# A change to a kernel

A Trainium2 kernel in raw Bass for eight cores. Each change is traced through the code before it is run; then its result is given, and at the end why.

## The inputs

The reference program's inputs, by name, type and shape, before any split over the cores:

~~~text
L0_attn_a_x: float32 [8, 2048, 1024]
L0_attn_a_Wq: float32 [1024, 1024]
L0_attn_a_Wk: float32 [1024, 1024]
L0_attn_a_Wv: float32 [1024, 1024]
L0_attn_b_norm1_w: float32 [1024]
L0_attn_b_Wq: float32 [1024, 1024]
L0_attn_b_Wk: float32 [1024, 1024]
L0_attn_b_Wv: float32 [1024, 1024]
L0_attn_b_beta_w: float32 [1024, 1]
L0_attn_b_beta_b: float32 [1]
L0_attn_b_Wo: float32 [1024, 1024]
L0_attn_b_alpha_logit: float32 [1024]
L0_attn_b_norm2_w: float32 [1024]
L0_attn_b_w_gate: float32 [1024, 2048]
L0_attn_b_w_up: float32 [1024, 2048]
L0_attn_b_w_down: float32 [2048, 1024]
L0_ffn_w_router: float32 [1024]
L0_ffn_W1: float32 [1024, 4096]
L0_ffn_b1: float32 [4096]
L0_ffn_W2: float32 [4096, 1024]
L0_ffn_b2: float32 [1024]
~~~

## The kernel

This version passes the check below. Parts that the changes do not touch are left out, as marked.

~~~python
import numpy as np
import ml_dtypes
from contextlib import ExitStack
import concourse.bass as bass
import concourse.mybir as mybir
from concourse.bass_utils import run_bass_kernel_spmd
F32 = mybir.dt.float32
BF16 = mybir.dt.bfloat16
I32 = mybir.dt.int32
AF = mybir.ActivationFunctionType
ALU = mybir.AluOpType
AX = mybir.AxisListType.X
BF = ml_dtypes.bfloat16
P = 128
B = 8
T = 2048
D = 1024
HID = 2048
FF = 4096
GAMMA = 0.96875
C2 = 256
NT = T // P
ND = D // P
NDC = T // C2
SELW = D + 4
DVE_STATS = (0, 4)
NGRP = 2 * NT
NUNIT = 4 * NT
NSLOT = 8
NPE = 7
def build_consts():
    c = {}
    c['ident16'] = np.eye(P, dtype=np.float32).astype(BF)
    c['ident32'] = np.eye(P, dtype=np.float32)
    c['ones32'] = np.ones((P, P), dtype=np.float32)
    jj = np.arange(P)[:, None]
    ii = np.arange(P)[None, :]
    c['mask_jle'] = (jj <= ii).astype(np.float32).astype(BF)
    c['mask_gt'] = (jj > ii).astype(np.float32).astype(BF)
    c['mask_jlt'] = (jj < ii).astype(np.float32).astype(BF)
    c['ones16'] = np.ones((P, 1), dtype=np.float32).astype(BF)
    tok = np.arange(P)[:, None] + P * np.arange(NT)[None, :]
    c['tokid'] = tok.astype(np.float32)
    c['nlater'] = (T - 1 - tok).astype(np.float32)
# ... lines 45 to 47 left out
    c['eps_rms'] = np.full((P, 1), 1e-06, dtype=np.float32)
    mean_scale = [-1.0 if bi in DVE_STATS else -32.0 for bi in range(B)]
    c['mean_scale'] = np.tile(np.array(mean_scale, dtype=np.float32), (P, 1))
    return c
SIGNALS = [
# ... lines 53 to 72 left out
    [('a_owntr', 16), ('ab_dgmm', 4)],
    [('a_ownev', 16), ('ab_ssv', 1)],
    [('a_qmm', 16), ('ab_P0', 1)],
    [('a_qev', 16), ('ab_wos', 1)],
    [('a_stat', 32), ('ab_pmm', 64)],
    [('a_coef', 32), ('ab_pev', 64)],
    [('a_diag', 112), ('ab_invT', 4)],
    [('a_ymm', 64), ('ab_invTe', 4)],
    [('a_z', 16)],
    [('a_ysum', 16), ('ab_invA', 24)],
    [('a_ytr', 16), ('ab_invAe', 24)],
    [('a_yev', 16), ('ab_invC', 24)],
    [('a_mmm', 8), ('ab_invCe', 24)],
    [('a_scan', 8), ('ab_MT', 1)],
    [('a_prod', 16), ('ab_tmm0', 36)],
    [('a_xadd0', 64), ('ab_wk_ld', 16), ('ab_wd0', 16)],
    [('a_xadd1', 64), ('ab_wo_ld', 16), ('ab_wg1', 16)],
    [('a_xadd2', 64), ('ab_wq_ld', 16), ('ab_wu1', 16)],
    [('a_xadd3', 64)],
# ... lines 92 to 167 left out
class Mem:
    def __init__(self, nc, es):
        self.nc = nc
        self.es = es
    def sb(self, name, shape, dtype):
        return self.es.enter_context(self.nc.sbuf_tensor(name, list(shape), dtype))
    def ps(self, name, shape, dtype=F32):
        return self.es.enter_context(self.nc.psum_tensor(name, list(shape), dtype))
def build_nc():
    consts = build_consts()
    nc = bass.Bass('TRN2', target_bir_lowering=False)
    x_all = nc.dram_tensor('x_all', [B, T, D], F32, kind='ExternalInput').ap()
    wD = {}
    for nm, shape in [('aWq', [D, D]), ('aWk', [D, D]), ('aWv', [D, D]), ('f_router', [1, D]), ('fW1', [D, FF]), ('fb1', [P, FF // P]), ('fW2', [FF, D]), ('fb2', [1, D]), ('b_n1', [P, D // P]), ('bWq', [D, D]), ('bWk', [D, D]), ('bWv', [D, D]), ('b_betaw', [P, D // P]), ('b_betab', [1, 1]), ('bWo', [D, D]), ('b_alpha', [P, D // P]), ('b_n2', [P, D // P]), ('b_gate', [D, HID]), ('b_up', [D, HID]), ('b_down', [HID, D])]:
        wD[nm] = nc.dram_tensor(nm, shape, F32, kind='ExternalInput').ap()
    cD = {}
    for nm, arr in consts.items():
        dt = BF16 if arr.dtype == BF else F32
        cD[nm] = nc.dram_tensor('c_' + nm, list(arr.shape), dt, kind='ExternalInput').ap()
    out = nc.dram_tensor('out', [T, D], F32, kind='ExternalOutput').ap()
    sel_dram = nc.dram_tensor('sel_dram', [T // 2, SELW // 2], F32)
    y_dram = nc.dram_tensor('y_dram', [T, D], F32)
    upd_dram = nc.dram_tensor('upd_dram', [T // 2 + 1, D], F32)
    cD['zrow'] = nc.dram_tensor('c_zrow', [1, D], F32, kind='ExternalInput').ap()
# ... lines 192 to 196 left out
def emit(b, consts, cD, wD, x_all, out, sel_dram, upd_dram, y_dram):
# ... lines 198 to 200 left out
    for line in SIGNALS:
        h = b.es.enter_context(nc.semaphore(line[0][0]))
# ... lines 203 to 206 left out
    def sem(name):
        return handles[name]
    def at(name, count):
        return bases[name] + count
    def total(name):
        return totals[name]
# ... lines 213 to 215 left out
    x_tok = b.sb('x_tok', (P, NT * D), F32)
    cS = {}
    for nm, arr in consts.items():
        dt = BF16 if arr.dtype == BF else F32
        cS[nm] = b.sb('cs_' + nm, arr.shape, dt)
    st = {nm: b.sb('st_' + nm, (P, NT), F32) for nm in ['rstd', 'nmr', 'rstd1']}
    ag2 = b.sb('st_ag2', (P, 2 * NT), F32)
# ... lines 223 to 226 left out
    idx_add = b.sb('idx_add', (P, NT), I32)
    m_flag = b.sb('m_flag', (P, NT), BF16)
    idx_sel = b.sb('idx_sel', (P, 8), I32)
    w_sel = b.sb('w_sel', (P, 8), F32)
    fb1_s = b.sb('fb1_s', (P, FF // P), F32)
    mv = b.sb('a_mv', (P, 2 * B * NT), F32)
    dotw = b.sb('a_dotw', (P, B * NT), F32)
    coef = b.sb('a_coef', (P, B * NT), F32)
    inv4 = b.sb('a_inv4', (P, 4), F32)
    aw8 = b.sb('a_aw8', (P, 2 * B), F32)
    nbias = b.sb('a_nbias', (P, NT), F32)
    orst = b.sb('a_orst', (P, NT), F32)
    onmr = b.sb('a_onmr', (P, NT), F32)
    nmean = b.sb('a_nmean', (P, NT), F32)
    inv8 = b.sb('a_inv8', (P, B * NT), F32)
    sbn = b.sb('a_sbn', (P, 12), F32)
    bn12 = mv[:, 0:12 * NT]
    ab_v8, ab_rec8, ab_sq8 = (dotw[:, k * 2 * NT:(k + 1) * 2 * NT] for k in range(3))
    m_rec, m_score, m_dot, m_a1, m_a2, m_red, m_nb, m_cum = (coef[:, k * NT:(k + 1) * NT] for k in range(8))
    arena = (nc.sbuf_base + 31) // 32 * 32
    def at_kib(name, shape, dtype, kib):
        return nc.alloc_sbuf_tensor_at(name, list(shape), dtype, offset=arena + int(kib * 1024))
# ... lines 249 to 260 left out
    MOD_AT = [dict(xn=0, acc=0, sel_fm=34, w1=50, sel_tok=66, h1q=66, w2=84, sdg=100, cmp=108),
              dict(xn=34, acc=34, sel_fm=0, w1=98, sel_tok=66.25, h1q=66.25, w2=114, sdg=16, cmp=24)]
    MOD_SHAPE = dict(xn=((P, NT * SELW), BF16), acc=((P, 8 * D), F32), sel_fm=((P, ND * D), BF16), w1=((P, ND * D), BF16),
                     sel_tok=((P, 8 * SELW), BF16), h1q=((P, 8 * D), BF16), w2=((P, ND * D), BF16), sdg=((P, T), F32), cmp=((P, 2 * T), BF16))
    mod_buf = [{nm: at_kib(f'm{inv}_{nm}', MOD_SHAPE[nm][0], MOD_SHAPE[nm][1], kib) for nm, kib in MOD_AT[inv].items()} for inv in range(2)]
    def stage_psum(name):
        es_ps = ExitStack()
        pa = [es_ps.enter_context(nc.psum_tensor(f'{name}_a{i}', [P, 512], F32)) for i in range(6)]
        pr = es_ps.enter_context(nc.psum_tensor(f'{name}_r', [P, 1024], F32))
        es_ps.close()
        return pa, pr
    def center_router(v, r_bc):
        v.tensor_reduce(out=m_red[:, 0:1], in_=r_bc[:, :], axis=AX, op=ALU.add)
        v.drain()
        v.tensor_scalar(out=m_red[:, 0:1], in0=m_red[:, 0:1], scalar1=-1.0 / D, scalar2=None, op0=ALU.mult)
        v.drain()
        v.tensor_scalar(out=r_bc[:, :], in0=r_bc[:, :], scalar1=m_red[:, 0:1], scalar2=None, op0=ALU.add)
        v.drain()
    def router_dot_tile(v, inv, tt, i):
        v.scalar_tensor_tensor(out=dot_scrs[inv][i % 2], in0=x_tok[:, tt * D:(tt + 1) * D], scalar=1.0, in1=r_bcs[inv][:, :],
                               op0=ALU.mult, op1=ALU.mult, accum_out=m_dot[:, tt:tt + 1])
        if i % 2 == 1:
            v.drain()
    def emit_attn_a():
# ... lines 285 to 291 left out
        decay = at_kib('decay', (P, T), F32, 100)
        wvs_bc = at_kib('wvs_bc', (P, D), F32, 112)
        ownln = at_kib('ownln', (P, D), BF16, 116)
        ownfm = at_kib('ownfm', (P, D), BF16, 118)
        y16 = at_kib('y16', (P, D), BF16, 120)
        scr_v = at_kib('scr_v', (P, 2 * D), BF16, 122)
        diag = at_kib('diag', (P, B * P), F32, 126)
        scr_s = at_kib('scr_s', (P, 3 * D), BF16, 130)
# ... lines 300 to 302 left out
        yps = [es_ps.enter_context(nc.psum_tensor(f'yps{i}', [P, D], F32)) for i in range(2)]
        qps = es_ps.enter_context(nc.psum_tensor('qps', [P, D], F32))
        trq = es_ps.enter_context(nc.psum_tensor('trq', [P, D], BF16))
        try_ = es_ps.enter_context(nc.psum_tensor('try', [P, D], BF16))
        es_ps.close()
        es_ps = ExitStack()
        mps = [es_ps.enter_context(nc.psum_tensor(f'mps{i}', [P, T], F32)) for i in range(2)]
        es_ps.close()
        y_fm3 = y_fm[:, :].rearrange('p (dt t) -> p dt t', dt=ND)
        def x_tile(n):
            slot = n % (2 * NSLOT)
            return ring[:, slot * D:(slot + 1) * D]
        def unit_of(n):
            return n // 2
        def z_of(tt):
            return x_tok[:, (NT - 2 + tt % 2) * D:(NT - 1 + tt % 2) * D]
        def diag_no(n):
            return n // B * NPE + n % B + 1
        def ymm_no(u):
            return u // 4 * 4 + u % 4 + 1
        def diag_of(n):
            return diag[:, n % B * P:(n % B + 1) * P]
        @blk.sync
# ... lines 326 to 341 left out
                s.dma_start(out=ring[:, 2 * k * D:2 * (k + 1) * D].rearrange('p (q d) -> p q d', q=2),
                            in_=x_all[bi:bi + 2, tt * P:(tt + 1) * P, :].rearrange('b p d -> p b d')).then_inc(sem(f'a_ld{k}'), 16)
        @blk.gpsimd
        def attn_a_gpsimd(g):
            g.reg_mov(bc_reg, T // 2 - 1)
            g.reg_mov(bc2_reg, T - 1)
            g.reg_mov(bcz_reg, T // 2)
            for nm in consts:
                g.dma_start(out=cS[nm][:, :], in_=cD[nm]).then_inc(sem('ld_c'), 16)
            g.wait_ge(sem('a_wvmm'), at('a_wvmm', 1))
            g.dma_start(out=wq16[:, :].rearrange('p (k n) -> p k n', k=ND),
                        in_=wD['aWq'].rearrange('(k p) n -> p k n', p=P)).then_inc(sem('a_wq'), 16)
            for gi in range(NGRP):
                g.wait_ge(sem('a_coef'), at('a_coef', gi + 1))
                for j in range(4):
                    n = 4 * gi + j
                    if n % B >= NPE:
                        continue
                    if gi >= 2 and j % 2 == 0:
                        g.wait_ge(sem('a_ymm'), at('a_ymm', ymm_no(unit_of(n - B))))
                    g.tensor_scalar(out=diag_of(n), in0=cS['ident32'][:, :], scalar1=coef[:, n:n + 1], scalar2=1.0,
                                    op0=ALU.mult, op1=ALU.mult).then_inc(sem('a_diag'), 1)
            g.wait_ge(sem('a_qmm'), at('a_qmm', NT))
            g.dma_start(out=wk16[:, :].rearrange('p (k n) -> p k n', k=ND),
                        in_=wD['aWk'].rearrange('(k p) n -> p k n', p=P)).then_inc(sem('a_wk'), 16)
            g.wait_ge(sem('a_ytr'), at('a_ytr', NT))
            g.dma_start(out=r_bcs[0][:, :], in_=wD['f_router'][0, :].partition_broadcast(P)).then_inc(sem('v0_ldr'), 16)
            g.dma_start(out=b2_bcs[0][:, :], in_=wD['fb2'][0, :].partition_broadcast(P)).then_inc(sem('v0_ldb2'), 16)
            g.dma_start(out=fb1_s[:, :], in_=wD['fb1']).then_inc(sem('ld_fb1'), 16)
            for i in range(NT):
                c, side = divmod(i, 2)
                tt = c + side * (NT // 2)
# ... lines 374 to 385 left out
        def attn_a_scalar(s):
            def stats(gi):
                js = [j for j in range(4) if 4 * (gi % 2) + j not in DVE_STATS]
                s.drain()
                for q, j in enumerate(js):
                    n = 4 * gi + j
                    u = unit_of(n)
                    s.wait_ge(sem(f'a_ld{u % NSLOT}'), at(f'a_ld{u % NSLOT}', 16 * (u // NSLOT + 1)))
                    s.activation(out=scr_s[:, q * D:(q + 1) * D], in_=x_tile(n), func=AF.Identity, scale=1.0 / (32.0 * D),
                                 accum_out=mv[:, 2 * n:2 * n + 1])
                s.drain()
                for q, j in enumerate(js):
                    n = 4 * gi + j
                    ii = s.activation(out=scr_s[:, q * D:(q + 1) * D], in_=x_tile(n), func=AF.Square, scale=-1.0 / 32.0,
                                      bias=mv[:, 2 * n:2 * n + 1], accum_out=mv[:, 2 * n + 1:2 * n + 2])
                ii.then_inc(sem('a_stat'), 1)
            def own_norm(tt):
                s.wait_ge(sem('a_coef'), at('a_coef', 2 * tt + 1))
                s.activation(out=orst[:, tt:tt + 1], in_=inv8[:, B * tt:B * tt + 1], func=AF.Sqrt)
                s.drain()
                s.activation(out=onmr[:, tt:tt + 1], in_=nmean[:, tt:tt + 1], func=AF.Identity, scale=orst[:, tt:tt + 1])
                s.drain()
                if tt >= 1:
                    s.wait_ge(sem('a_owntr'), at('a_owntr', tt))
                s.activation(out=ownln[:, :], in_=x_tile(B * tt), func=AF.Identity, scale=orst[:, tt:tt + 1],
                             bias=onmr[:, tt:tt + 1]).then_inc(sem('a_ownln'), 1)
            def z_scale(tt):
                n = B * tt + NPE
                s.wait_ge(sem('a_coef'), at('a_coef', 2 * tt + 2))
                if tt >= 2:
                    s.wait_ge(sem('a_ysum'), at('a_ysum', tt - 1))
                s.activation(out=z_of(tt), in_=x_tile(n), func=AF.Identity, scale=coef[:, n:n + 1]).then_inc(sem('a_z'), 1)
            def q_evict(tt):
                s.wait_ge(sem('a_qmm'), at('a_qmm', tt + 1))
                if tt >= NT - 2:
                    s.wait_ge(sem('a_ysum'), at('a_ysum', tt + 1))
                for h in range(2):
                    ii = s.activation(out=x_tok[:, tt * D + h * 512:tt * D + (h + 1) * 512],
                                      in_=qps[:, h * 512:(h + 1) * 512], func=AF.Identity)
                ii.then_inc(sem('a_qev'), 1)
            for k, dt in enumerate((2, 3, 6, 7)):
# ... lines 427 to 430 left out
                ii = s.activation(out=scr_s[:, k % 3 * D:(k % 3 + 1) * D], in_=wv32[:, dt * D:(dt + 1) * D], func=AF.Identity,
                                  accum_out=wvs_col[:, dt:dt + 1])
            ii.then_inc(sem('a_wvsum_s'), 1)
            for tt in range(NT):
# ... lines 435 to 444 left out
            for i in range(NT):
# ... lines 446 to 450 left out
                s.activation(out=scr_s[:, 0:D], in_=x_tok[:, tt * D:(tt + 1) * D], func=AF.Identity, scale=1.0 / (32.0 * D),
                             accum_out=ag2[:, 2 * tt:2 * tt + 1])
                s.drain()
                s.activation(out=scr_s[:, D:2 * D], in_=x_tok[:, tt * D:(tt + 1) * D], func=AF.Square, scale=-1.0 / 32.0,
                             bias=ag2[:, 2 * tt:2 * tt + 1], accum_out=ag2[:, 2 * tt + 1:2 * tt + 2]).then_inc(sem('a_tstat'), 1)
        @blk.tensor
        def attn_a_tensor(t):
            t.wait_ge(sem('ld_c'), at('ld_c', total('ld_c')))
            t.wait_ge(sem('a_wvdiag'), at('a_wvdiag', 1))
            for dt in range(ND):
                ii = t.matmul(qps[:, dt * P:(dt + 1) * P], lhsT=cS['ones32'][:, :], rhs=wvd[:, dt * P:(dt + 1) * P],
                              start=True, stop=True)
            ii.then_inc(sem('a_wvmm'), 1)
            def y_rows(gi):
                tt = gi // 2
                if gi % 2 == 0 and tt >= 2:
                    t.wait_ge(sem('a_ysum'), at('a_ysum', tt - 1))
                for j in range(4):
                    n = 4 * gi + j
                    if n % B >= NPE:
                        continue
                    t.wait_ge(sem('a_diag'), at('a_diag', diag_no(n)))
                    for h in range(2):
                        ii = t.matmul(yps[tt % 2][:, h * 512:(h + 1) * 512], lhsT=diag_of(n),
                                      rhs=x_tile(n)[:, h * 512:(h + 1) * 512], start=(n % B == 0), stop=(n % B == NPE - 1))
                    if j % 2 == 1 or n % B == NPE - 1:
                        ii.then_inc(sem('a_ymm'), 1)
            def own_transpose(tt):
                t.wait_ge(sem('a_ownln'), at('a_ownln', tt + 1))
                if tt >= 1:
                    t.wait_ge(sem('a_ownev'), at('a_ownev', tt))
                for dt in range(ND):
                    ii = t.transpose(out=trq[:, dt * P:(dt + 1) * P], in_=ownln[:, dt * P:(dt + 1) * P],
                                     identity=cS['ident16'][:, :])
                ii.then_inc(sem('a_owntr'), 1)
            def own_project(tt):
                if tt == 0:
                    t.wait_ge(sem('a_wq'), at('a_wq', 16))
                    t.wait_ge(sem('a_coef'), at('a_coef', 1))
                else:
                    t.wait_ge(sem('a_qev'), at('a_qev', tt))
                t.wait_ge(sem('a_ownev'), at('a_ownev', tt + 1))
                for h in range(2):
                    for dt in range(ND):
                        ii = t.matmul(qps[:, h * 512:(h + 1) * 512], lhsT=ownfm[:, dt * P:(dt + 1) * P],
                                      rhs=wq16[:, dt * D + h * 512:dt * D + (h + 1) * 512],
                                      start=(dt == 0), stop=(dt == ND - 1))
                ii.then_inc(sem('a_qmm'), 1)
            def y_transpose(tt):
                t.wait_ge(sem('a_ysum'), at('a_ysum', tt + 1))
                if tt >= 1:
                    t.wait_ge(sem('a_yev'), at('a_yev', tt))
                for dt in range(ND):
                    ii = t.transpose(out=try_[:, dt * P:(dt + 1) * P], in_=y16[:, dt * P:(dt + 1) * P],
                                     identity=cS['ident16'][:, :])
                ii.then_inc(sem('a_ytr'), 1)
            y_rows(0)
# ... lines 508 to 529 left out
        @blk.vector
        def attn_a_vector(v):
            for dt in (0, 1, 4, 5):
                if dt % 2 == 0:
                    v.wait_ge(sem(f'a_wv{dt // 2}'), at(f'a_wv{dt // 2}', 16))
                ii = v.tensor_reduce(out=wvs_col[:, dt:dt + 1], in_=wv32[:, dt * D:(dt + 1) * D], axis=AX, op=ALU.add)
            ii.then_inc(sem('a_wvsum_v'), 1)
            def tiles(gi):
                for j in range(4):
                    n = 4 * gi + j
                    u = unit_of(n)
                    v.wait_ge(sem(f'a_ld{u % NSLOT}'), at(f'a_ld{u % NSLOT}', 16 * (u // NSLOT + 1)))
                    v.scalar_tensor_tensor(out=scr_v[:, j % 2 * D:(j % 2 + 1) * D], in0=x_tile(n), scalar=1.0, in1=wvs_bc[:, :],
                                           op0=ALU.mult, op1=ALU.mult, accum_out=dotw[:, n:n + 1])
                    if 4 * (gi % 2) + j in DVE_STATS:
                        v.bn_stats(sbn[:, 0:6], x_tile(n)[:, 0:512])
                        v.bn_stats(sbn[:, 6:12], x_tile(n)[:, 512:1024])
                    elif j == 1:
                        v.drain()
                        v.bn_aggr(mv[:, 8 * gi:8 * gi + 2], sbn[:, :])
                v.drain()
            def coefs(gi):
                c0 = 4 * gi
                v.wait_ge(sem('a_stat'), at('a_stat', gi + 1))
                v.tensor_scalar(out=inv4[:, 0:4], in0=mv[:, 2 * c0 + 1:2 * c0 + 8:2], scalar1=1e-05, scalar2=None, op0=ALU.add)
                if gi % 2 == 0:
                    tt = gi // 2
                    v.tensor_scalar(out=nmean[:, tt:tt + 1], in0=mv[:, 2 * c0:2 * c0 + 1], scalar1=-1.0, scalar2=None, op0=ALU.mult)
                v.drain()
                v.reciprocal(out=inv8[:, c0:c0 + 4], in_=inv4[:, 0:4])
                v.drain()
                v.tensor_tensor(out=coef[:, c0:c0 + 4], in0=dotw[:, c0:c0 + 4], in1=inv8[:, c0:c0 + 4],
                                op=ALU.mult).then_inc(sem('a_coef'), 1)
                v.drain()
            def mean_term(tt):
                c0 = B * tt
                v.tensor_tensor(out=aw8[:, 0:B], in0=coef[:, c0:c0 + B], in1=cS['mean_scale'][:, :], op=ALU.mult)
                v.drain()
                v.scalar_tensor_tensor(out=aw8[:, B:2 * B], in0=mv[:, 2 * c0:2 * c0 + 16:2], scalar=1.0, in1=aw8[:, 0:B],
                                       op0=ALU.mult, op1=ALU.mult, accum_out=nbias[:, tt:tt + 1])
            def own_evict(tt):
                v.wait_ge(sem('a_owntr'), at('a_owntr', tt + 1))
                if tt >= 1:
                    v.wait_ge(sem('a_qmm'), at('a_qmm', tt))
                v.tensor_copy(ownfm[:, :], trq[:, :]).then_inc(sem('a_ownev'), 1)
            def y_finish(tt):
                v.wait_ge(sem('a_ymm'), at('a_ymm', ymm_no(4 * tt + 3)))
                v.wait_ge(sem('a_z'), at('a_z', tt + 1))
                if tt >= 1:
                    v.wait_ge(sem('a_ytr'), at('a_ytr', tt))
                v.drain()
                for h in range(2):
                    ii = v.scalar_tensor_tensor(out=y16[:, h * 512:(h + 1) * 512], in0=yps[tt % 2][:, h * 512:(h + 1) * 512],
                                                scalar=nbias[:, tt:tt + 1], in1=z_of(tt)[:, h * 512:(h + 1) * 512], op0=ALU.add, op1=ALU.add)
                ii.then_inc(sem('a_ysum'), 1)
            def y_evict(tt):
                v.wait_ge(sem('a_ytr'), at('a_ytr', tt + 1))
                v.tensor_copy(y_fm3[:, :, tt * P:(tt + 1) * P],
                              try_[:, :].rearrange('p (dt t) -> p dt t', dt=ND)).then_inc(sem('a_yev'), 1)
            v.wait_ge(sem('a_wvsum_s'), at('a_wvsum_s', 1))
            v.wait_ge(sem('ld_c'), at('ld_c', total('ld_c')))
            v.drain()
            for dt in range(ND):
                ii = v.tensor_scalar(out=wvd[:, dt * P:(dt + 1) * P], in0=cS['ident32'][:, :], scalar1=wvs_col[:, dt:dt + 1],
                                     scalar2=None, op0=ALU.mult)
            ii.then_inc(sem('a_wvdiag'), 1)
            v.wait_ge(sem('a_wvmm'), at('a_wvmm', 1))
            v.tensor_reduce(out=wvs_mean, in_=qps[:, :], axis=AX, op=ALU.add)
            v.drain()
            v.tensor_scalar(out=wvs_mean, in0=wvs_mean, scalar1=-1.0 / D, scalar2=None, op0=ALU.mult)
            v.drain()
            v.tensor_scalar(out=wvs_bc[:, :], in0=qps[:, :], scalar1=wvs_mean, scalar2=None, op0=ALU.add)
            v.drain()
            for tt in range(NT):
                tiles(2 * tt)
                coefs(2 * tt)
                if tt >= 1:
                    own_evict(tt - 1)
                    y_finish(tt - 1)
                tiles(2 * tt + 1)
                coefs(2 * tt + 1)
                mean_term(tt)
                if tt >= 1:
                    y_evict(tt - 1)
            own_evict(NT - 1)
            y_finish(NT - 1)
            y_evict(NT - 1)
            v.memset(decay[:, :], GAMMA)
            v.drain()
            def router_dot(i):
                c, side = divmod(i, 2)
                tt = c + side * (NT // 2)
                v.wait_ge(sem(f'a_xadd{i % 4}'), at(f'a_xadd{i % 4}', 16 * (i // 4 + 1)))
                router_dot_tile(v, 0, tt, i)
# ... lines 624 to 642 left out
    def bn_tile_hook(v, tt):
        v.drain()
        v.bn_stats(bn12[:, 12 * tt:12 * tt + 6], x_tok[:, tt * D:tt * D + 512])
        v.bn_stats(bn12[:, 12 * tt + 6:12 * tt + 12], x_tok[:, tt * D + 512:(tt + 1) * D])
    bstat = inv8
    ab_beta = bstat[:, 0:NT]
    ab_eb = bstat[:, 16:24]
# ... lines 650 to 667 left out
    def norm_stats(v, j):
        v.wait_ge(sem(f'ab_xin{j}'), at(f'ab_xin{j}', 32))
        for tt in (2 * j, 2 * j + 1):
            v.bn_stats(bn12[:, 12 * tt:12 * tt + 6], x_tok[:, tt * D:tt * D + 512])
            v.bn_stats(bn12[:, 12 * tt + 6:12 * tt + 12], x_tok[:, tt * D + 512:(tt + 1) * D])
    def norm_group_roots(v, g):
        v.drain()
        for tt in range(4 * g, 4 * g + 4):
            v.bn_aggr(ag2[:, 2 * tt:2 * tt + 2], bn12[:, 12 * tt:12 * tt + 12])
        v.drain()
        var4 = ag2[:, 8 * g + 1:8 * g + 8:2]
        v.tensor_scalar(out=ab_v8[:, 8 * g:8 * g + 4], in0=var4, scalar1=1e-05, scalar2=None, op0=ALU.add)
        v.tensor_scalar(out=ab_v8[:, 8 * g + 4:8 * g + 8], in0=var4, scalar1=1.0 + 1e-06, scalar2=1e-11, op0=ALU.mult, op1=ALU.add)
        v.drain()
        v.reciprocal(out=ab_rec8[:, 8 * g:8 * g + 8], in_=ab_v8[:, 8 * g:8 * g + 8]).then_inc(sem('ab_rec'), 1)
    def norm_sqrt(s, g):
        s.wait_ge(sem('ab_rec'), at('ab_rec', g + 1))
        s.activation(out=ab_sq8[:, 8 * g:8 * g + 8], in_=ab_rec8[:, 8 * g:8 * g + 8], func=AF.Sqrt).then_inc(sem('ab_sq'), 1)
    def norm_scales(v, g):
        v.wait_ge(sem('ab_sq'), at('ab_sq', g + 1))
        mean4 = ag2[:, 8 * g:8 * g + 8:2]
        v.tensor_copy(ab_s1[:, 4 * g:4 * g + 4], ab_sq8[:, 8 * g:8 * g + 4])
        v.scalar_tensor_tensor(out=ab_nb[:, 4 * g:4 * g + 4], in0=mean4, scalar=-1.0, in1=ab_sq8[:, 8 * g:8 * g + 4],
                               op0=ALU.mult, op1=ALU.mult)
        v.tensor_copy(asc[:, 4 * g:4 * g + 4], ab_sq8[:, 8 * g + 4:8 * g + 8])
        v.scalar_tensor_tensor(out=bsc[:, 4 * g:4 * g + 4], in0=mean4, scalar=-1.0, in1=ab_sq8[:, 8 * g + 4:8 * g + 8],
                               op0=ALU.mult, op1=ALU.mult).then_inc(sem('ab_asc'), 1)
    def emit_mod(inv):
        V = f'v{inv}_'
        NQ4 = FF // D
        L = mod_buf[inv]
# ... lines 699 to 710 left out
        bc = es_ps.enter_context(nc.psum_tensor(V + 'bc', [P, T], F32))
        rk = es_ps.enter_context(nc.psum_tensor(V + 'rk', [P, 512], F32))
        selps = [es_ps.enter_context(nc.psum_tensor(V + f'selps{i}', [P, D], BF16)) for i in range(2)]
        pos = es_ps.enter_context(nc.psum_tensor(V + 'pos', [P, 512], F32))
        es_ps.close()
        es_ps = ExitStack()
        h1ps = [es_ps.enter_context(nc.psum_tensor(V + f'h1ps{i}', [P, 512], F32)) for i in range(4)]
        h2ps = [es_ps.enter_context(nc.psum_tensor(V + f'h2ps{i}', [P, 512], F32)) for i in range(4)]
        es_ps.close()
        @blk.gpsimd
        def mod_gpsimd(g):
            for tt in range(NT):
                g.wait_ge(sem(V + 'idx'), at(V + 'idx', tt // 4 + 1))
                g.wait_ge(sem(V + 'xn'), at(V + 'xn', tt + 1))
                g.indirect_dma_start(out=selv, out_offset=bass.IndirectOffsetOnAxis(idx_tok[:, tt:tt + 1], axis=0),
                                     in_=xn32[:, tt * SELW // 2:(tt + 1) * SELW // 2], in_offset=None, bounds_check=bc_reg,
                                     oob_is_err=False).then_inc(sem(V + f'scat{tt // 4}'), 16)
            for q in range(1, NQ4):
# ... lines 729 to 784 left out
        def mod_vector(v):
# ... lines 786 to 789 left out
            v.drain()
            v.reciprocal(out=m_rec[:, :], in_=m_rec[:, :]).then_inc(sem(V + 'inv'), 1)
            v.wait_ge(sem(V + 'rstd'), at(V + 'rstd', 1))
            v.drain()
            v.tensor_tensor(out=m_score[:, :], in0=m_dot[:, :], in1=st['rstd'][:, :], op=ALU.mult).then_inc(sem(V + 'score'), 1)
            v.scalar_tensor_tensor(out=st['nmr'][:, :], in0=ag2[:, 0::2], scalar=mean_f, in1=st['rstd'][:, :], op0=ALU.mult, op1=ALU.mult)
            v.tensor_scalar(out=st['rstd1'][:, :], in0=st['rstd'][:, :], scalar1=1.0, scalar2=None, op0=ALU.add).then_inc(sem(V + 'nmr'), 1)
            v.drain()
            for g in range(4):
# ... lines 799 to 802 left out
            def rank_step(J):
                v.wait_ge(sem(V + 'bc'), at(V + 'bc', 4))
                if J >= 2:
                    v.wait_ge(sem(V + 'rks'), at(V + 'rks', J - 1))
                c0 = J % 2 * T
                n = T - (J + 1) * P
                ii = v.scalar_tensor_tensor(out=cmp_[:, c0:c0 + P], in0=bc[:, J * P:(J + 1) * P], scalar=m_score[:, J:J + 1],
                                            in1=cS['mask_jlt'][:, :], op0=ALU.is_le, op1=ALU.mult, accum_out=m_a2[:, J:J + 1])
                if n > 0:
                    ii = v.tensor_scalar(out=cmp_[:, c0 + P:c0 + P + n], in0=bc[:, (J + 1) * P:T], scalar1=m_score[:, J:J + 1],
                                         scalar2=None, op0=ALU.is_le, op1=ALU.add, accum_out=m_a1[:, J:J + 1])
                ii.then_inc(sem(V + 'cmp'), 1)
# ... lines 815 to 830 left out
            def place(g):
                cols = slice(4 * g, 4 * g + 4)
                v.wait_ge(sem(V + 'pos'), at(V + 'pos', g + 1))
                v.drain()
                v.tensor_tensor(out=idx_tok[:, cols], in0=pos[:, cols], in1=m_nb[:, cols], op=ALU.add).then_inc(sem(V + 'idx'), 1)
                if inv == 0:
                    v.scalar_tensor_tensor(out=idx_add[:, cols], in0=pos[:, cols], scalar=1.0, in1=m_flag[:, cols],
                                           op0=ALU.add, op1=ALU.mult).then_inc(sem(V + 'gidx'), 1)
# ... lines 839 to 903 left out
            def positions(g):
                t.wait_ge(sem(V + 'flag'), at(V + 'flag', g + 1))
                t.matmul(pos[:, 4 * g:4 * g + 4], lhsT=cS['mask_jlt'][:, :], rhs=m_flag[:, 4 * g:4 * g + 4], start=True, stop=False)
                t.matmul(pos[:, 4 * g:4 * g + 4], lhsT=cS['ones32'][:, :], rhs=m_cum[:, 4 * g:4 * g + 4],
                         start=False, stop=True).then_inc(sem(V + 'pos'), 1)
# ... lines 909 to 954 left out
    es_mtr.enter_context(nc.psum_tensor('ab_mpad', [P, T], F32))
    mtr = [es_mtr.enter_context(nc.psum_tensor(f'ab_mtr{i}', [P, D], BF16)) for i in range(2)]
    es_mtr.close()
    def m_group_sums(v, lo, hi):
        v.drain()
        for tt in range(lo, hi):
            v.bn_aggr(ag2[:, 2 * tt:2 * tt + 2], bn12[:, 12 * tt:12 * tt + 12])
        v.drain()
        v.tensor_tensor(out=ab_ms[:, lo:hi], in0=ag2[:, 2 * lo:2 * hi:2], in1=ag2[:, 2 * lo:2 * hi:2], op=ALU.mult)
        v.drain()
        v.scalar_tensor_tensor(out=ab_ms[:, lo:hi], in0=ag2[:, 2 * lo + 1:2 * hi:2], scalar=1e-06, in1=ab_ms[:, lo:hi],
                               op0=ALU.add, op1=ALU.add)
        v.drain()
        v.reciprocal(out=ab_ms[:, lo:hi], in_=ab_ms[:, lo:hi]).then_inc(sem('ab_m_ms'), 1)
    def m_group_root(s, lo, hi):
        s.wait_ge(sem('ab_m_ms'), at('ab_m_ms', (8, 12, 14, 15, 16).index(hi) + 1))
        s.activation(out=ab_rstd[:, lo:hi], in_=ab_ms[:, lo:hi], func=AF.Sqrt).then_inc(sem('ab_m_rstd'), 1)
        s.drain()
    def m_normalize(s, tt):
        if tt >= 2:
            s.wait_ge(sem('ab_m_htr'), at('ab_m_htr', tt - 1))
        s.activation(out=m_rot[tt % 2][:, :], in_=x_tok[:, tt * D:(tt + 1) * D], func=AF.Identity,
                     scale=ab_rstd[:, tt:tt + 1]).then_inc(sem('ab_m_hem'), 1)
    def m_transpose(t, tt):
        t.wait_ge(sem('ab_m_hem'), at('ab_m_hem', tt + 1))
        if tt >= 2:
            t.wait_ge(sem('ab_m_hev'), at('ab_m_hev', tt - 1))
        for dt in range(ND):
            ii = t.transpose(out=mtr[tt % 2][:, dt * P:(dt + 1) * P], in_=m_rot[tt % 2][:, dt * P:(dt + 1) * P],
                             identity=cS['ident16'][:, :])
        ii.then_inc(sem('ab_m_htr'), 1)
    def m_evict(v, tt):
        v.wait_ge(sem('ab_m_htr'), at('ab_m_htr', tt + 1))
        v.tensor_tensor(out=xfm16[:, :].rearrange('p (dt t) -> p dt t', dt=ND)[:, :, tt * P:(tt + 1) * P],
                        in0=mtr[tt % 2][:, :].rearrange('p (dt t) -> p dt t', dt=ND),
                        in1=n2w.unsqueeze(2).to_broadcast([P, ND, P]), op=ALU.mult).then_inc(sem('ab_m_hev'), 1)
    def emit_attnb():
        V = 'ab_'
        NSB = 4
# ... lines 994 to 1007 left out
        big = [es_ps.enter_context(nc.psum_tensor(f'ab_big{i}', [P, T], F32)) for i in range(2)]
        es_ps.close()
        es_ps = ExitStack()
        htr = [es_ps.enter_context(nc.psum_tensor(f'ab_ht{i}', [P, D], BF16)) for i in range(2)]
        es_ps.close()
        es_ps = ExitStack()
        bank = [es_ps.enter_context(nc.psum_tensor(f'ab_bank{i}', [P, 512], F32)) for i in range(8)]
        es_ps.close()
        es_ps = ExitStack()
        bank0h = es_ps.enter_context(nc.psum_tensor('ab_bank0h', [P, 512], BF16))
# ... lines 1018 to 1023 left out
        def w_ps(i, h):
            return bank[2 * (i % 2) + h]
        def fm_sb(buf, sb, dt, lo=0, hi=512):
            return buf[:, sb * 4096 + dt * 512 + lo:sb * 4096 + dt * 512 + hi]
        def fm_tile(buf, tt, dt):
            return fm_sb(buf, tt // 4, dt, tt % 4 * P, (tt % 4 + 1) * P)
        def g_tile(I, j):
            if I == 3:
                return gq3[:, j * 512:(j + 1) * 512]
            base = (12 * 2048, 8 * 2048, 12 * 2048)[I]
            return xt16[:, base + j * 512:base + (j + 1) * 512]
        def qk_tile(I, j):
            if I == 3:
                return gq3[:, 8192 + j * 512:8192 + (j + 1) * 512]
            if I == 2 and j >= 5:
                return q_fm[:, (j - 5) * 512:(j - 4) * 512]
            base = (13 * 2048, 10 * 2048, 12 * 2048 + 11 * 512)[I]
            return xt16[:, base + j * 512:base + (j + 1) * 512]
        def tiles_of(I):
            lst = []
            for j in range(4 * I + 4):
                if j < 4 * I + 3:
                    lst.append(('g', I, j))
                lst.append(('q', I, j))
            return lst
        def row_tiles(i):
            I, il = divmod(i, 4)
            if I + 1 >= NSB:
                return []
            lst = tiles_of(I + 1)
            n = len(lst)
            return lst[il * n // 4:(il + 1) * n // 4]
        def tile_no(kind, I, j):
            if kind == 'g':
                return sum(4 * k + 3 for k in range(I)) + j
            return sum(4 * k + 4 for k in range(I)) + j
        M_TILES = {12: ((), (0, 1)), 13: ((2, 3), (4, 5)), 14: ((6, 7), (8, 9)), 15: ((10, 11), (12, 13))}
        M_GROUP = {7: (0, 8), 11: (8, 12), 13: (12, 14), 14: (14, 15), 15: (15, 16)}
        INV = [(g, kind, lev) for g in range(4) for kind, lev in [('T', 0)] + [x for lev in range(1, 7) for x in (('A', lev), ('C', lev))]]
        @blk.gpsimd
        def attn_b_gpsimd(g):
            g.wait_ge(sem(V + 'hem'), at(V + 'hem', 4))
            g.wait_ge(sem(V + 'xst0'), at(V + 'xst0', 16))
            g.dma_start(out=bwo.rearrange('p (k n) -> p k n', k=ND), in_=wD['bWo'].rearrange('(k p) n -> p k n', p=P)).then_inc(sem(V + 'wo_ld'), 16)
            g.wait_ge(sem(V + 'hem'), at(V + 'hem', 8))
            g.wait_ge(sem(V + 'xst1'), at(V + 'xst1', 16))
            g.dma_start(out=bwq.rearrange('p (k n) -> p k n', k=ND), in_=wD['bWq'].rearrange('(k p) n -> p k n', p=P)).then_inc(sem(V + 'wq_ld'), 16)
# ... lines 1071 to 1090 left out
        def attn_b_vector(v):
            def h_evict(tt):
                v.wait_ge(sem(V + 'htr'), at(V + 'htr', tt + 1))
                sb, tl = divmod(tt, 4)
                v.tensor_tensor(out=h_fm[:, sb * 4096:(sb + 1) * 4096].rearrange('p (dt t) -> p dt t', dt=ND)[:, :, tl * P:(tl + 1) * P],
                                in0=htr[tt % 2][:, :].rearrange('p (dt t) -> p dt t', dt=ND),
                                in1=n1w.unsqueeze(2).to_broadcast([P, ND, P]), op=ALU.mult).then_inc(sem(V + 'hev'), 1)
            def norm_group(g):
                norm_stats(v, 2 * g)
                norm_stats(v, 2 * g + 1)
                norm_group_roots(v, g)
                norm_scales(v, g)
# ... lines 1103 to 1140 left out
            v.drain()
            v.tensor_scalar(out=ab_ssm, in0=ab_ss[:, 0:NT], scalar1=1e-24, scalar2=None, op0=ALU.max).then_inc(sem(V + 'ssv'), 1)
            v.drain()
            v.reciprocal(out=ab_q2[:, :], in_=ab_ssm)
# ... lines 1145 to 1153 left out
            for g, kind, lev in INV:
                cols = slice(g * 512, (g + 1) * 512)
                k = 6 * g + lev
                if kind == 'T':
                    v.wait_ge(sem(V + 'invT'), at(V + 'invT', g + 1))
                    v.tensor_copy(inv_pt, bank0h[:, :])
                    v.tensor_tensor(out=inv_mt[:, cols].rearrange('p (q t) -> p q t', q=4), in0=bank0h[:, :].rearrange('p (q t) -> p q t', q=4),
                                    in1=cS['ident16'][:, :].unsqueeze(1).to_broadcast([P, 4, P]), op=ALU.add).then_inc(sem(V + 'invTe'), 1)
                elif kind == 'A':
                    v.wait_ge(sem(V + 'invA'), at(V + 'invA', k))
# ... lines 1164 to 1192 left out
            def o_add(i):
                v.wait_ge(sem(V + 'xl'), at(V + 'xl', i + 1))
                v.wait_ge(sem(V + 'omm'), at(V + 'omm', i + 1))
                for h in range(2):
                    lo = i * D + h * 512
                    ii = v.tensor_tensor(out=x_tok[:, lo:lo + 512], in0=o_ps[h][:, :], in1=x_tok[:, lo:lo + 512], op=ALU.add)
                ii.then_inc(sem(V + 'oev'), 1)
                bn_tile_hook(v, i)
                if i in M_GROUP:
                    m_group_sums(v, *M_GROUP[i])
# ... lines 1203 to 1226 left out
            def h_tile(tt):
                if tt % 4 == 0:
                    s.wait_ge(sem(V + 'asc'), at(V + 'asc', tt // 4 + 1))
                if tt >= 2:
                    s.wait_ge(sem(V + 'htr'), at(V + 'htr', tt - 1))
                s.activation(out=m_rot[tt % 2][:, :], in_=x_tok[:, tt * D:(tt + 1) * D], func=AF.Identity,
                             scale=asc[:, tt:tt + 1], bias=bsc[:, tt:tt + 1]).then_inc(sem(V + 'hem'), 1)
            def k_evict(n):
                sb, c = divmod(n, ND)
                s.wait_ge(sem(V + 'kmm'), at(V + 'kmm', n + 1))
                s.activation(out=fm_sb(k_fm, sb, c), in_=pj[n % 4][:, :], func=AF.Identity).then_inc(sem(V + 'kev'), 1)
# ... lines 1238 to 1270 left out
            def g_evict(I, j):
                lo = (max(-1, j - 4 * I) + 1) * P
                n = tile_no('g', I, j)
                s.wait_ge(sem(V + 'tmm0'), at(V + 'tmm0', n + 1))
                s.activation(out=g_tile(I, j)[:, lo:512], in_=bankG[:, lo:512], func=AF.Identity).then_inc(sem(V + 'tev0'), 1)
# ... lines 1276 to 1301 left out
            def h_transpose(tt):
                t.wait_ge(sem(V + 'hem'), at(V + 'hem', tt + 1))
                if tt >= 2:
                    t.wait_ge(sem(V + 'hev'), at(V + 'hev', tt - 1))
                for dt in range(ND):
                    ii = t.transpose(out=htr[tt % 2][:, dt * P:(dt + 1) * P], in_=m_rot[tt % 2][:, dt * P:(dt + 1) * P],
                                     identity=cS['ident16'][:, :])
                ii.then_inc(sem(V + 'htr'), 1)
            def k_unit(n):
                sb, c = divmod(n, ND)
                if c == 0:
                    t.wait_ge(sem(V + 'hev'), at(V + 'hev', 4 * sb + 4))
                if n >= 4:
                    t.wait_ge(sem(V + 'kev'), at(V + 'kev', n - 3))
                for dt in range(ND):
                    ii = t.matmul(pj[n % 4][:, :], lhsT=bwk[:, dt * D + c * P:dt * D + (c + 1) * P], rhs=fm_sb(h_fm, sb, dt),
                                  start=dt == 0, stop=dt == ND - 1)
                ii.then_inc(sem(V + 'kmm'), 1)
# ... lines 1320 to 1407 left out
            def kq_tile(kind, I, j):
                n = tile_no(kind, I, j)
                jj = max(-1, j - 4 * I)
                which = 0 if kind == 'g' else 1
                lo = (jj + 1) * P if kind == 'g' else max(0, jj) * P
                if n >= 1:
                    t.wait_ge(sem(V + f'tev{which}'), at(V + f'tev{which}', n))
                src = k_fm if kind == 'g' else q_fm
                dst = bankG if kind == 'g' else bankQ
                for dt in range(ND):
                    ii = t.matmul(dst[:, lo:512], lhsT=fm_tile(k_fm, j, dt), rhs=fm_sb(src, I, dt, lo), start=dt == 0, stop=dt == ND - 1)
                ii.then_inc(sem(V + f'tmm{which}'), 1)
            def w_first(i):
                I, il = divmod(i, 4)
                for h in range(2):
                    if i >= 2:
                        t.wait_ge(sem(V + f'uev{h}'), at(V + f'uev{h}', i - 1))
                    ii = t.matmul(w_ps(i, h)[:, :], lhsT=cS['nident16'][:, :], rhs=u_tok[:, i * D + h * 512:i * D + (h + 1) * 512],
                                  start=True, stop=i == 0)
                    if i == 0:
                        ii.then_inc(sem(V + f'wmm{h}'), 1)
                    for j in range(i - 1):
                        t.matmul(w_ps(i, h)[:, :], lhsT=g_tile(I, j)[:, il * P:(il + 1) * P],
                                 rhs=u_tok[:, j * D + h * 512:j * D + (h + 1) * 512], start=False, stop=False)
            def w_last(i):
                I, il = divmod(i, 4)
                for h in range(2):
                    t.wait_ge(sem(V + f'uev{h}'), at(V + f'uev{h}', i))
                    j = i - 1
                    t.matmul(w_ps(i, h)[:, :], lhsT=g_tile(I, j)[:, il * P:(il + 1) * P],
                             rhs=u_tok[:, j * D + h * 512:j * D + (h + 1) * 512], start=False, stop=True).then_inc(sem(V + f'wmm{h}'), 1)
            def u_solve(i):
                for h in range(2):
                    t.wait_ge(sem(V + f'wev{h}'), at(V + f'wev{h}', i + 1))
                    t.matmul(w_ps(i, h)[:, :], lhsT=inv_mt[:, i * P:(i + 1) * P], rhs=u_tok[:, i * D + h * 512:i * D + (h + 1) * 512],
                             start=True, stop=True).then_inc(sem(V + f'umm{h}'), 1)
            def o_row(i):
                I, il = divmod(i, 4)
                if i >= 1:
                    t.wait_ge(sem(V + 'oev'), at(V + 'oev', i))
                t.wait_ge(sem(V + 'tev1'), at(V + 'tev1', tile_no('q', I, 4 * I + 3) + 1))
                for h in range(2):
                    t.wait_ge(sem(V + f'uev{h}'), at(V + f'uev{h}', i + 1))
                    for j in range(i + 1):
                        ii = t.matmul(o_ps[h][:, :], lhsT=qk_tile(I, j)[:, il * P:(il + 1) * P],
                                      rhs=u_tok[:, j * D + h * 512:j * D + (h + 1) * 512], start=j == 0, stop=j == i)
                ii.then_inc(sem(V + 'omm'), 1)
# ... lines 1455 to 1489 left out
    def emit_mlp():
        V = 'ab_'
        NTB = NT // 4
# ... lines 1493 to 1497 left out
            def block_stats(tb):
                for tt in range(4 * tb, 4 * tb + 4):
                    v.wait_ge(sem(V + f'pk{tt % 4}'), at(V + f'pk{tt % 4}', 16 * (tt // 4 + 1)))
                    v.bn_stats(bn12[:, 12 * tt:12 * tt + 6], x_tok[:, tt * D:tt * D + 512])
                    v.bn_stats(bn12[:, 12 * tt + 6:12 * tt + 12], x_tok[:, tt * D + 512:(tt + 1) * D])
                    router_dot_tile(v, 1, tt, tt)
                v.drain()
                for tt in range(4 * tb, 4 * tb + 4):
                    v.bn_aggr(ag2[:, 2 * tt:2 * tt + 2], bn12[:, 12 * tt:12 * tt + 12])
# ... lines 1507 to 1588 left out
            def load_gate(fh):
                g.dma_start(out=wg_buf[:, :].rearrange('p (k n) -> p k n', k=ND), in_=wD['b_gate'].rearrange('(k p) n -> p k n', p=P)[:, :, fh * D:(fh + 1) * D]).then_inc(sem(V + f'wg{fh}'), 16)
            def load_up(fh):
                g.dma_start(out=wu_buf[:, :].rearrange('p (k n) -> p k n', k=ND), in_=wD['b_up'].rearrange('(k p) n -> p k n', p=P)[:, :, fh * D:(fh + 1) * D]).then_inc(sem(V + f'wu{fh}'), 16)
            def load_down(fh):
                g.dma_start(out=wd_buf[:, :].rearrange('p (k n) -> p k n', k=ND), in_=wD['b_down'].rearrange('(k p) n -> p k n', p=P)[:, fh * ND:(fh + 1) * ND, :]).then_inc(sem(V + f'wd{fh}'), 16)
# ... lines 1595 to 1624 left out
_CACHE = {}
# ... lines 1626 to 1643 left out
~~~

## The check

Each version is built for the chip and then run in the instruction-level simulator with its race detector on. The run must end, and the outputs must be finite and agree with the reference within bounds. A version can fail by a data race, a semaphore race, a deadlock, NaN or inf, wrong values, a read of memory that it has not written, or a refusal by the build. The simulator fills memory that was never written with NaN and refuses most reads of bytes that still belong to an earlier tile.

## Change 1, to the kernel above

~~~diff
--- before.py
+++ after.py
@@ -79,6 +79,9 @@
     [('a_diag', 112), ('ab_invT', 4)],
     [('a_ymm', 64), ('ab_invTe', 4)],
     [('a_z', 16)],
+    [('a_dots', 32)],
+    [('a_nb', 16)],
+    [('a_c8', 16)],
     [('a_ysum', 16), ('ab_invA', 24)],
     [('a_ytr', 16), ('ab_invAe', 24)],
     [('a_yev', 16), ('ab_invC', 24)],
@@ -233,6 +236,7 @@
     dotw = b.sb('a_dotw', (P, B * NT), F32)
     coef = b.sb('a_coef', (P, B * NT), F32)
     inv4 = b.sb('a_inv4', (P, 4), F32)
+    neg1 = b.sb('a_neg1', (P, 4), F32)
     aw8 = b.sb('a_aw8', (P, 2 * B), F32)
     nbias = b.sb('a_nbias', (P, NT), F32)
     orst = b.sb('a_orst', (P, NT), F32)
@@ -348,19 +352,46 @@
             g.reg_mov(bcz_reg, T // 2)
             for nm in consts:
                 g.dma_start(out=cS[nm][:, :], in_=cD[nm]).then_inc(sem('ld_c'), 16)
+            g.memset(neg1[:, :], -1.0)
             g.wait_ge(sem('a_wvmm'), at('a_wvmm', 1))
             g.dma_start(out=wq16[:, :].rearrange('p (k n) -> p k n', k=ND),
                         in_=wD['aWq'].rearrange('(k p) n -> p k n', p=P)).then_inc(sem('a_wq'), 16)
+            def coefs(gi):
+                c0 = 4 * gi
+                g.wait_ge(sem('a_dots'), at('a_dots', gi + 1))
+                g.wait_ge(sem('a_stat'), at('a_stat', gi + 1))
+                if gi % 2 == 0:
+                    tt = gi // 2
+                    g.tensor_scalar(out=nmean[:, tt:tt + 1], in0=mv[:, 2 * c0:2 * c0 + 1], scalar1=-1.0, scalar2=None, op0=ALU.mult)
+                g.tensor_scalar(out=inv4[:, 0:4], in0=mv[:, 2 * c0 + 1:2 * c0 + 8:2], scalar1=1e-05, scalar2=None, op0=ALU.add)
+                g.drain()
+                g.tensor_tensor(out=inv8[:, c0:c0 + 4], in0=inv4[:, 0:4], in1=neg1[:, 0:4], op=ALU.pow).then_inc(sem('a_coef'), 1)
+                g.drain()
+            def mean_term(tt):
+                c0 = B * tt
+                g.tensor_tensor(out=coef[:, c0:c0 + B], in0=dotw[:, c0:c0 + B], in1=inv8[:, c0:c0 + B], op=ALU.mult).then_inc(sem('a_c8'), 1)
+                g.drain()
+                g.tensor_tensor(out=aw8[:, 0:B], in0=coef[:, c0:c0 + B], in1=cS['mean_scale'][:, :], op=ALU.mult)
+                g.drain()
+                g.tensor_tensor(out=aw8[:, B:2 * B], in0=mv[:, 2 * c0:2 * c0 + 16:2], in1=aw8[:, 0:B], op=ALU.mult)
+                g.drain()
+                g.tensor_tensor(out=aw8[:, 0:4], in0=aw8[:, B:B + 4], in1=aw8[:, B + 4:B + 8], op=ALU.add)
+                g.drain()
+                g.tensor_tensor(out=aw8[:, 4:6], in0=aw8[:, 0:2], in1=aw8[:, 2:4], op=ALU.add)
+                g.drain()
+                g.tensor_tensor(out=nbias[:, tt:tt + 1], in0=aw8[:, 4:5], in1=aw8[:, 5:6], op=ALU.add).then_inc(sem('a_nb'), 1)
             for gi in range(NGRP):
-                g.wait_ge(sem('a_coef'), at('a_coef', gi + 1))
+                coefs(gi)
                 for j in range(4):
                     n = 4 * gi + j
                     if n % B >= NPE:
                         continue
                     if gi >= 2 and j % 2 == 0:
                         g.wait_ge(sem('a_ymm'), at('a_ymm', ymm_no(unit_of(n - B))))
-                    g.tensor_scalar(out=diag_of(n), in0=cS['ident32'][:, :], scalar1=coef[:, n:n + 1], scalar2=1.0,
+                    g.tensor_scalar(out=diag_of(n), in0=cS['ident32'][:, :], scalar1=dotw[:, n:n + 1], scalar2=inv8[:, n:n + 1],
                                     op0=ALU.mult, op1=ALU.mult).then_inc(sem('a_diag'), 1)
+                if gi % 2 == 1:
+                    mean_term(gi // 2)
             g.wait_ge(sem('a_qmm'), at('a_qmm', NT))
             g.dma_start(out=wk16[:, :].rearrange('p (k n) -> p k n', k=ND),
                         in_=wD['aWk'].rearrange('(k p) n -> p k n', p=P)).then_inc(sem('a_wk'), 16)
@@ -411,7 +442,7 @@
                              bias=onmr[:, tt:tt + 1]).then_inc(sem('a_ownln'), 1)
             def z_scale(tt):
                 n = B * tt + NPE
-                s.wait_ge(sem('a_coef'), at('a_coef', 2 * tt + 2))
+                s.wait_ge(sem('a_c8'), at('a_c8', tt + 1))
                 if tt >= 2:
                     s.wait_ge(sem('a_ysum'), at('a_ysum', tt - 1))
                 s.activation(out=z_of(tt), in_=x_tile(n), func=AF.Identity, scale=coef[:, n:n + 1]).then_inc(sem('a_z'), 1)
@@ -486,7 +517,7 @@
             def own_project(tt):
                 if tt == 0:
                     t.wait_ge(sem('a_wq'), at('a_wq', 16))
-                    t.wait_ge(sem('a_coef'), at('a_coef', 1))
+                    t.wait_ge(sem('a_dots'), at('a_dots', 1))
                 else:
                     t.wait_ge(sem('a_qev'), at('a_qev', tt))
                 t.wait_ge(sem('a_ownev'), at('a_ownev', tt + 1))
@@ -536,37 +567,22 @@
             ii.then_inc(sem('a_wvsum_v'), 1)
             def tiles(gi):
                 for j in range(4):
+                    if j == 2 and gi % 2 == 1 and gi >= 3:
+                        own_evict(gi // 2 - 1)
+                        y_finish(gi // 2 - 1)
                     n = 4 * gi + j
                     u = unit_of(n)
                     v.wait_ge(sem(f'a_ld{u % NSLOT}'), at(f'a_ld{u % NSLOT}', 16 * (u // NSLOT + 1)))
-                    v.scalar_tensor_tensor(out=scr_v[:, j % 2 * D:(j % 2 + 1) * D], in0=x_tile(n), scalar=1.0, in1=wvs_bc[:, :],
-                                           op0=ALU.mult, op1=ALU.mult, accum_out=dotw[:, n:n + 1])
+                    ii = v.scalar_tensor_tensor(out=scr_v[:, j % 2 * D:(j % 2 + 1) * D], in0=x_tile(n), scalar=1.0, in1=wvs_bc[:, :],
+                                                op0=ALU.mult, op1=ALU.mult, accum_out=dotw[:, n:n + 1])
                     if 4 * (gi % 2) + j in DVE_STATS:
                         v.bn_stats(sbn[:, 0:6], x_tile(n)[:, 0:512])
                         v.bn_stats(sbn[:, 6:12], x_tile(n)[:, 512:1024])
                     elif j == 1:
                         v.drain()
                         v.bn_aggr(mv[:, 8 * gi:8 * gi + 2], sbn[:, :])
+                ii.then_inc(sem('a_dots'), 1)
                 v.drain()
-            def coefs(gi):
-                c0 = 4 * gi
-                v.wait_ge(sem('a_stat'), at('a_stat', gi + 1))
-                v.tensor_scalar(out=inv4[:, 0:4], in0=mv[:, 2 * c0 + 1:2 * c0 + 8:2], scalar1=1e-05, scalar2=None, op0=ALU.add)
-                if gi % 2 == 0:
-                    tt = gi // 2
-                    v.tensor_scalar(out=nmean[:, tt:tt + 1], in0=mv[:, 2 * c0:2 * c0 + 1], scalar1=-1.0, scalar2=None, op0=ALU.mult)
-                v.drain()
-                v.reciprocal(out=inv8[:, c0:c0 + 4], in_=inv4[:, 0:4])
-                v.drain()
-                v.tensor_tensor(out=coef[:, c0:c0 + 4], in0=dotw[:, c0:c0 + 4], in1=inv8[:, c0:c0 + 4],
-                                op=ALU.mult).then_inc(sem('a_coef'), 1)
-                v.drain()
-            def mean_term(tt):
-                c0 = B * tt
-                v.tensor_tensor(out=aw8[:, 0:B], in0=coef[:, c0:c0 + B], in1=cS['mean_scale'][:, :], op=ALU.mult)
-                v.drain()
-                v.scalar_tensor_tensor(out=aw8[:, B:2 * B], in0=mv[:, 2 * c0:2 * c0 + 16:2], scalar=1.0, in1=aw8[:, 0:B],
-                                       op0=ALU.mult, op1=ALU.mult, accum_out=nbias[:, tt:tt + 1])
             def own_evict(tt):
                 v.wait_ge(sem('a_owntr'), at('a_owntr', tt + 1))
                 if tt >= 1:
@@ -575,9 +591,9 @@
             def y_finish(tt):
                 v.wait_ge(sem('a_ymm'), at('a_ymm', ymm_no(4 * tt + 3)))
                 v.wait_ge(sem('a_z'), at('a_z', tt + 1))
+                v.wait_ge(sem('a_nb'), at('a_nb', tt + 1))
                 if tt >= 1:
                     v.wait_ge(sem('a_ytr'), at('a_ytr', tt))
-                v.drain()
                 for h in range(2):
                     ii = v.scalar_tensor_tensor(out=y16[:, h * 512:(h + 1) * 512], in0=yps[tt % 2][:, h * 512:(h + 1) * 512],
                                                 scalar=nbias[:, tt:tt + 1], in1=z_of(tt)[:, h * 512:(h + 1) * 512], op0=ALU.add, op1=ALU.add)
@@ -602,15 +618,10 @@
             v.drain()
             for tt in range(NT):
                 tiles(2 * tt)
-                coefs(2 * tt)
-                if tt >= 1:
-                    own_evict(tt - 1)
-                    y_finish(tt - 1)
+                if tt >= 2:
+                    y_evict(tt - 2)
                 tiles(2 * tt + 1)
-                coefs(2 * tt + 1)
-                mean_term(tt)
-                if tt >= 1:
-                    y_evict(tt - 1)
+            y_evict(NT - 2)
             own_evict(NT - 1)
             y_finish(NT - 1)
             y_evict(NT - 1)
~~~

### Trace

1. Hunks in order.
 - SIGNALS gains `a_dots` 32, `a_nb` 16 and `a_c8` 16, each on its own semaphore.
 - New SBUF tensor `neg1` (P,4) F32.
 - GpSimd: memset of `neg1`; `coefs` and `mean_term` move here (`inv4`, `nmean`, `inv8`, `coef`, `aw8`, `nbias`). The diag takes `dotw` and `inv8` as its two scalars.
 - `z_scale` waits on `a_c8`; `own_project(0)` waits on `a_dots`.
 - Vector: `tiles` increments `a_dots` and runs `own_evict`/`y_finish` at j=2 of odd groups. `coefs` and `mean_term` are gone.
 - `y_finish` waits on `a_nb` and loses `v.drain()`; `y_evict` runs later.

2. Counts. `a_dots` is raised once per `tiles(gi)`, gi=0..31: 32. `a_coef` is raised once per GpSimd `coefs`: 32, as declared. `a_c8` and `a_nb` are raised for gi=1,3,..,31: 16 each. `a_diag` stays at 7·16=112. The totals agree.

3. Does `a_dots` cover everything GpSimd reads? For gi=0, Vector issues dot 0, `bn_stats` twice, dot 1, drain, `bn_aggr` into mv[0:2], dots 2 and 3, and the increment sits on dot 3. `ii` is not replaced by `own_evict` or `y_finish`, because theirs are local. The Trainium skill's PSUM page gives Vector a strict FIFO queue and puts completion signals on the engine instruction. So dots 0..3 and the aggregate precede the count. For gi=3, dots 2 and 3 simply come after the evictions. The ScalarE part of `mv` is covered by `g.wait_ge(sem('a_stat'), at('a_stat', gi + 1))`.

4. GpSimd `coefs`, gi=0: `nmean` col 0 and `inv4` are written, then `g.drain()`, then pow reads `inv4` and `neg1`. Who writes `neg1`? `g.memset(neg1[:, :], -1.0)`, earlier on the same engine and before that drain. Pow of var+1e-5 to -1 is the reciprocal; the variance is non-negative, so the base is positive. The result carries `a_coef` and is followed by a drain, so the diag reads a finished `inv8`. At gi=1 `inv4` is overwritten after that drain. All operands are F32 in SBUF; no GpSimd operand is in PSUM. The skill does not say whether GpSimd takes pow or two pointer scalars; it does say two pointer scalars on Vector must share a dtype, and these do.

5. Diag value: ident·dotw·inv8 equals the old ident·coef·1. Slot reuse for n≥8 still waits on `a_ymm` of `unit_of(n - B)`.

6. `mean_term(0)`: coef[0:8] is written with `a_c8`, then a drain. aw8[0:8]=coef·mean_scale, drain; aw8[8:16]=mv means·aw8[0:8], drain. aw8[0:4] takes four pair sums, drain; aw8[4:6] takes two, drain; the last add gives `nbias`. All eight terms enter exactly once. The next write of `aw8`, in `mean_term(1)`, follows several drains. Each step works on the same partitions, so no Q7 core reads another core's share. `mean_scale` and `ident32` are loaded before Vector passes its full `ld_c` wait, which precedes `a_dots` 1.

7. ScalarE consumers. `own_norm(tt)` waits on `a_coef` 2tt+1, reached after `nmean` was drained and `inv8` written. `z_scale(tt)` reads coef[8tt+7], written by the instruction that raises `a_c8`. Its old wait on `a_coef` 2tt+2 would no longer cover that column; the new wait does.

8. `own_project(0)` overwrites `qps`, which Vector reads to form `wvs_bc`. The reads and a drain precede dot 0, so `a_dots` 1 covers them.

9. Removed drain in `y_finish`. It guarded `nbias` when Vector wrote it. Now `nbias` comes from GpSimd under `v.wait_ge(sem('a_nb'), at('a_nb', tt + 1))`. `yps` comes from the PE, z from ScalarE, and the old `y16` read is covered by `a_ytr`. Nothing Vector wrote recently is read here.

10. Ring reuse. The sync waits are left out. Does `a_ymm` of a group still imply all statistics reads? It needs `a_diag`, which needs `coefs(gi)`, which needs both `a_dots` and `a_stat`. The implication is unchanged, and `a_coef` still implies both.

11. Trips of the Vector loop. tt=0: tiles(0), tiles(1). tt=1: tiles(2), then in tiles(3) at j=2 `own_evict(0)`, `y_finish(0)`. tt=2: tiles(4), `y_evict(0)`, tiles(5) with `y_finish(1)`. tt=15: tiles(30), `y_evict(13)`, tiles(31) with `y_finish(14)`; then `y_evict(14)`, `own_evict(15)`, `y_finish(15)`, `y_evict(15)`. Every index occurs once, and `y_finish(15)` needs `a_ytr` 15, whose transpose needs `a_yev` 14, from `y_evict(13)`.

12. Can it lock? `y_finish(0)` needs `a_ymm` 4, `a_z` 1 and `a_nb` 1. These need dots of groups 0 and 1, while Vector has published 3. Middle trip tt=8: `y_finish(7)` in tiles(17) needs `a_nb` 8, from `mean_term(7)` after the gi=15 diags. Those wait on y rows of gi=13, whose diags were made two groups earlier. `a_ytr` 7 needs `a_yev` 6, from `y_evict(5)` in trip 7. So nothing reaches back into tiles(17).

13. New coupling: `a_coef` 2tt+1 now follows the diags of gi=2tt-1, hence y rows of gi=2tt-3. `y_rows(2tt-2)` waits on `a_ysum` tt-2 from `y_finish(tt-3)`, already behind Vector. The exact orders in the ScalarE and PE loops are left out, but `own_evict` and `y_finish` still come after publishing group 2tt and before group 2tt+1, as before. `q_evict(14)` waits on `y_finish(14)`, which needs nothing of group 31 beyond its first loads.

14. Later aliases. `m_rec` to `m_cum` live in `coef`, `ab_v8` in `dotw`, `bn12` in `mv`, `bstat` in `inv8`. Could the router dots overwrite `coef` while GpSimd reads it? `y_finish(15)` waits on `a_nb` 16, raised after the last GpSimd reads of `coef`, `dotw` and `mv`, and on `a_z` 16 for the ScalarE read. `own_evict(15)` covers the final `inv8` read.

15. `ab_pev` shares the `a_coef` semaphore, whose 32 increments are all behind `a_nb` 16 before the later stage. `neg1` itself holds 16 bytes per partition; the total cannot be formed from the printed lines.

16. Weighing: no fault is found. The riskiest new access is Vector reading GpSimd's `nbias` without a drain, closed by the `a_nb` wait. What remains is the unseen loop orders and the acceptance of pow on GpSimd. The forecast is a pass.

Verdict before the run: it passes the check (chance of passing: 80 in 100).

### Result

The version passed the check.

## Why change 1 passed

A near version failed with a data race:

~~~text
RaceCondition: Single-core race (core 0)
WRITE(scr_v_88) without proper synchronization with prior op WRITE(scr_v_88) which is DVE instruction #21, but this WRITE is only synchronized with DVE instructions through #19.
Prior Instruction I-2779 : DVE TensorScalarPtr out=[dt.bfloat16@scr_v_88_set:[[2048, 128], [1, 1024]], dt.float32@a_dotw_set+2:[[128, 128], [1, 1]]] in=[dt.float32@ring_80_set+2048:[[16384, 128], [1, 1024]], 1, dt.float32@wvs_bc_84_set:[[1024, 128], [1, 1024]]] op0=AluOpType.mult reverse0=False op1=AluOpType.mult reverse1=False apply_transpose=False is_tensor_scalar_addr=False is_scalar_tensor_tensor=True is_tensor_tensor_scan=False negate_second_output=False 
[cut]
~~~

From that version to this one:

~~~diff
--- before.py
+++ after.py
@@ -583,4 +583,5 @@
                         v.bn_aggr(mv[:, 8 * gi:8 * gi + 2], sbn[:, :])
                 ii.then_inc(sem('a_dots'), 1)
+                v.drain()
             def own_evict(tt):
                 v.wait_ge(sem('a_owntr'), at('a_owntr', tt + 1))
~~~

The weakest place is the reuse of `scr_v` between groups. Each dot writes half `j % 2`, so n=2 and n=4 both write half 0. Inside a group, the drain in `elif j == 1` separates dots 0 and 1 from dots 2 and 3. Across groups, the old kernel had the closing `v.drain()` of `tiles` and also the drains in `coefs`. This change moves `coefs` to GpSimd, and `tiles(2 * tt + 1)` can follow `tiles(2 * tt)` with no other Vector drain between them. The kept `v.drain()` after `ii.then_inc(sem('a_dots'), 1)` is then what orders n=2 before n=4.

The near version lacks exactly that line. Its message names the prior write as DVE instruction #21: output `scr_v` from column 0, accumulator `a_dotw` +2, input `ring` +2048, which is n=2. The later write is synchronized only through #19. The later instruction is cut; it is likely the dot of n=4.

The deciding rule, from the message, is that two writes by the Vector engine to the same bytes need synchronization, not just queue order. The VectorE page agrees in spirit: its pipeline flush does not make a same-engine read-after-write safe. It measures no write-after-write case, so harm on a chip is not run. The new `nbias` handoff is separately held by the `a_nb` wait.

The trace in hindsight. The forecast was right, but the trace never examined `scr_v`, the place the near version breaks. Steps 3, 6, 7, 9 and 12 to 14 close the handoffs of `dotw`, `coef`, `nbias` and the order of the Vector loop. The last sentence of step 14 is false as written: `own_evict(15)` covers the ScalarE read of `inv8` in `own_norm(15)`, but not the read in `mean_term(15)`. The final reads of `inv8` are GpSimd's, in the diags of group 31 and in `mean_term(15)`, and the `a_nb` 16 wait of `y_finish(15)` covers those. Step 1 is loose: "at j=2 of odd groups" should be odd groups from gi=3, as `gi >= 3` says and step 11 recounts. Step 3 infers from the queue order that dots 0 to 3 are finished at the count; the run accepts it. Steps 10 and 13 rest partly on left-out sync, ScalarE and PE lines, and step 4 left pow and two pointer scalars on GpSimd open. The result settles these for the build and the simulator, not for the chip.

To carry over. When work is moved off an engine, list the drains that leave with it and check every scratch buffer that engine rewrites in rotation, here `scr_v` across the group boundary, for a drain or wait that still separates the two writes.
